# A change to a kernel

A Trainium2 kernel in Tile. Each change is traced through the code before it is run; then its result is given, and at the end why.

## The inputs

From the reference program:

~~~python
kernel_name = 'mk_seq_preln_d1_jaxref_r8_61decb'
_drawn_inputs = setup_inputs
def setup_inputs(seed: int=0):
    np.random.seed(seed)
    _w = jnp.asarray
    def _L0_attn_setup():
        import jax, jax.numpy as jnp
        import numpy as np
        import math
        NH, NKV, D = (32, 8, 128)
        def _alibi_slopes(n):
            cp2 = 2 ** math.floor(math.log2(n))
            base = 2.0 ** (-8.0 / cp2)
            slopes = base ** np.arange(1, cp2 + 1, dtype=np.float32)
            if cp2 != n:
                extra_base = 2.0 ** (-4.0 / cp2)
                extra = extra_base ** np.arange(1, 1 + 2 * (n - cp2), 2, dtype=np.float32)
                slopes = np.concatenate([slopes, extra])
            return slopes.astype(np.float32)
        key = jax.random.key(seed)
        k1, k2, k3 = jax.random.split(key, 3)
        B, S, H = (4, 128, 512)
        qkv_out = NH * D + 2 * NKV * D
        return {'hidden_states': jax.random.normal(k1, (B, S, H), jnp.float32) * 0.02, 'w_qkv': jax.random.normal(k2, (H, qkv_out), jnp.float32) * 0.02, 'w_o': jax.random.normal(k3, (NH * D, H), jnp.float32) * 0.02}
    _L0_attn_in = _L0_attn_setup()
    def _L0_ffn_setup():
        import jax, jax.numpy as jnp
        import numpy as np
        IN_F = 512
        OUT_F = 512
        N_CLUSTERS = 64
        THRESHOLD = 0.01
        TEMPERATURE = 0.1
        BATCH, SEQ = (4, 256)
        key = jax.random.key(seed)
        k1, k2, k3, k4, k5 = jax.random.split(key, 5)
        s = 1.0 / np.sqrt(IN_F)
        return {'input': jax.random.normal(k1, (BATCH, SEQ, IN_F), dtype=jnp.float32), 'weight': jax.random.normal(k2, (OUT_F, IN_F), dtype=jnp.float32) * s, 'bias': jax.random.uniform(k3, (OUT_F,), dtype=jnp.float32, minval=-s, maxval=s), 'centroids': jax.random.normal(k4, (N_CLUSTERS, IN_F), dtype=jnp.float32) * s, 'assignments': jax.random.randint(k5, (OUT_F,), 0, N_CLUSTERS, dtype=jnp.int32)}
    _L0_ffn_in = _L0_ffn_setup()
    _d = {'L0_attn_hidden_states': _L0_attn_in['hidden_states'], 'L0_attn_w_qkv': _L0_attn_in['w_qkv'], 'L0_attn_w_o': _L0_attn_in['w_o'], 'L0_ffn_weight': _L0_ffn_in['weight'], 'L0_ffn_bias': _L0_ffn_in['bias'], 'L0_ffn_centroids': _L0_ffn_in['centroids'], 'L0_ffn_assignments': _L0_ffn_in['assignments']}
    _x0 = _d['L0_attn_hidden_states']
    _d['L0_attn_hidden_states'] = jax.random.normal(jax.random.fold_in(jax.random.key(seed), 1), (8, 256, 512), dtype=_x0.dtype)
    del _x0
    return _d
def setup_inputs(seed=0):
    import zlib
    import numpy as np
    out = dict(_drawn_inputs(seed))
    spreads = {}
    factors = {'L0_ffn_bias': 3.354}
    for name, (base, spread) in spreads.items():
        noise = np.random.default_rng([zlib.crc32(name.encode()), seed]).standard_normal(out[name].shape)
        drawn = base * np.exp(spread * noise) if base else spread * noise
        out[name] = jnp.asarray(drawn.astype(out[name].dtype))
    for name, factor in factors.items():
        out[name] = (out[name] * factor).astype(out[name].dtype)
    return out
~~~

## The kernel

This version passes the check below. Parts that the changes do not touch are left out, as marked.

~~~python
import math
from contextlib import ExitStack
import numpy as np
import concourse.bass as bass
import concourse.bacc as bacc
import concourse.tile as tile
from concourse import mybir
from concourse.bass import ts
from concourse.bass_utils import run_bass_kernel_spmd
from concourse.masks import make_identity
from concourse._compat import with_exitstack
F32 = mybir.dt.float32
# ... lines 13 to 15 left out
AX = mybir.AxisListType
PSUM = bass.MemoryType.PSUM
B, S, H = 8, 256, 512
NH, NKV, D = 32, 8, 128
G = NH // NKV
NCL = 64
P = 128
NC_H = H // P
PT_TOK = 2 * S
NPAIR = B // 2
TPP = PT_TOK // P
NT = B * S // P
EPS = 1e-5
THRESHOLD = 0.01
# ... lines 30 to 35 left out
def sqrt_distances():
    k = np.arange(P)[:, None]
    q = np.arange(S)[None, :]
# ... lines 39 to 41 left out
def block_kernel(
# ... lines 43 to 48 left out
    ffn_bias: bass.AP,
    centroids_t: bass.AP,
# ... lines 51 to 53 left out
):
    nc = tc.nc
    xf = x.flatten_outer_dims()
    of = out.flatten_outer_dims()
    slopes = alibi_slopes(NH)
    ctx.enter_context(tc.manual_schedule())
    const = ctx.enter_context(tc.tile_pool(name="const", bufs=1))
    wpool = ctx.enter_context(tc.tile_pool(name="w", bufs=1))
    work = ctx.enter_context(tc.tile_pool(name="work", bufs=1))
    small = ctx.enter_context(tc.tile_pool(name="small", bufs=4))
    dram = ctx.enter_context(tc.tile_pool(name="dram", bufs=4, space=bass.MemoryType.DRAM))
    p_acc = ctx.enter_context(tc.tile_pool(name="p_acc", bufs=3, space=PSUM))
    p_long = ctx.enter_context(tc.tile_pool(name="p_long", bufs=1, space=PSUM))
    p_sc = ctx.enter_context(tc.tile_pool(name="p_sc", bufs=2, space=PSUM))
    p_tp = ctx.enter_context(tc.tile_pool(name="p_tp", bufs=1, space=PSUM))
    x2_hbm = [dram.tile([PT_TOK, H], F32, tag=f"x2_hbm{p}", name=f"x2_hbm{p}", bufs=1) for p in range(NPAIR - 2)]
    y_hbm = [dram.tile([PT_TOK, H], F32, tag=f"y_hbm{p}", name=f"y_hbm{p}", bufs=1) for p in range(NPAIR - 2)]
    alibi_hbm = [dram.tile([P, G * S], F32, tag=f"al_hbm{kv}", name=f"al_hbm{kv}", bufs=1) for kv in range(NKV)]
    sub = ALU.subtract
    gp, ve = nc.gpsimd.tensor_tensor, nc.vector.tensor_tensor
    def a_side(raw, s1, s2, s4):
        return dict(A11=raw[0], A12=raw[1], A21=raw[2], A22=raw[3], S1=s1, S2=s2, S3=raw[2], S4=s4)
    def b_side(raw, t1, t2, t4):
        return dict(B11=raw[0], B12=raw[1], B21=raw[2], B22=raw[3], T1=t1, T2=t2, T3=raw[1], T4=t4)
    def a_sums(tt, a, which="S1 S2 S3 S4"):
        for s in which.split():
            if callable(a[s]):
                a[s] = a[s]()
            if s == "S1":
                tt(a["S1"], a["A21"], a["A22"], ALU.add)
            elif s == "S2":
                tt(a["S2"], a["S1"], a["A11"], sub)
            elif s == "S3":
                tt(a["S3"], a["A11"], a["A21"], sub)
            else:
                tt(a["S4"], a["A12"], a["S2"], sub)
    def b_sums(tt, b, which="T1 T2 T3 T4"):
        for s in which.split():
# ... lines 92 to 95 left out
            elif s == "T2":
                tt(b["T2"], b["B22"], b["T1"], sub)
            elif s == "T3":
# ... lines 99 to 101 left out
    FACTORS = {1: ("A11", "B11"), 2: ("A12", "B21"), 3: ("S4", "B22"), 4: ("A22", "T4"),
               5: ("S1", "T1"), 6: ("S2", "T2"), 7: ("S3", "T3")}
    def strassen(name, tag, a, b, pairs, c, n):
        ps = {}
        def product(i, bank, first):
            mms = pairs(a[FACTORS[i][0]], b[FACTORS[i][1]])
            for j, (cols, lhsT, rhs) in enumerate(mms):
# ... lines 109 to 112 left out
        def step(i):
            if i in (1, 5):
                pool, t = (p_long, tag) if i == 1 else (p_acc, "acc")
                ps[i] = pool.tile([P, 512], F32, tag=t, name=f"ps_{name}{'ac'[i == 5]}")
            if i in (1, 6, 7, 4):
                product(i, ps[1], i == 1)
                x = c[{1: 0, 6: 1, 7: 3, 4: 2}[i]]
                nc.scalar.copy(x, like(ps[1], x))
            elif i == 2:
                bank = p_acc.tile([P, 512], F32, tag="acc", name=f"ps_{name}b")
                product(2, bank, True)
                nc.vector.tensor_add(c[0], c[0], like(bank, c[0]))
            elif i == 5:
                product(5, ps[5], True)
                nc.vector.tensor_add(c[3], c[3], like(ps[5], c[3]))
            else:
                product(3, ps[5], False)
                nc.vector.tensor_add(c[1], c[1], like(ps[5], c[1]))
        return step
    x2 = {}
    def load_x2(t):
        x2[t] = work.tile([P, H], F32, tag="x2", name=f"x2_{t}", bufs=X2_BUFS)
        nc.sync.dma_start(x2[t], xf[ts(t, P), :])
    xn_sb = {}
    wv, wk, wq, wo = {}, {}, {}, {}
    HH = H // 2
    def load_wv(p, half, behind=None):
        w = wpool.tile([P, NC_H, 512], F32, tag="wv", name="wv")
        if behind is not None:
            nc.gpsimd.tensor_copy(w[:, 0, :1], behind[:, 0, :1])
        nc.sync.dma_start(
            w, w_qkv[:, (NH + NKV) * D + half * 512 : (NH + NKV) * D + (half + 1) * 512]
            .rearrange("(c p) n -> p c n", p=P))
        wv[p, half] = [w[:, 2 * k : 2 * k + 2, ts(m, HH)] for m in range(2) for k in range(2)]
    def load_w_ffn():
        w = wpool.tile([P, NC_H, H], F32, tag="wv", name="w_ffn")
        nc.sync.dma_start(w, w_ffn_t.rearrange("(c p) n -> p c n", p=P))
        return w
    def load_wk(p, j):
        w = wpool.tile([P, NC_H, 2 * D], F32, tag="wk", name="wk")
        nc.sync.dma_start(
            w, w_qkv[:, (NH + 2 * j) * D : (NH + 2 * j + 2) * D].rearrange("(c p) n -> p c n", p=P))
        wk[p, j] = [w[:, 2 * k : 2 * k + 2, ts(m, D)] for m in range(2) for k in range(2)]
    def sum_weights(tt, blocks, at, n, which="S1 S2 S3 S4"):
        s = wpool.tile([P, 3, 2, n], F32, tag="e_t", name="e_t")
        blocks[at] = a_side(blocks[at], *(s[:, j] for j in range(3)))
        a_sums(tt, blocks[at], which)
    def load_wq(g):
        kv = g % NKV
        w = wpool.tile([P, NC_H, G * D], F32, tag="wq", name="wq", bufs=2)
        nc.sync.dma_start(
            w, w_qkv[:, kv * G * D : (kv + 1) * G * D].rearrange("(c p) n -> p c n", p=P))
        v = w.rearrange("p (k c) (e m d) -> p k c e m d", k=2, e=2, m=2)
        s = [lambda n=n, b=b: wpool.tile([P, 2, 2, D], F32, tag=f"wq_{n}", name=f"wq_{n}", bufs=b)
             for n, b in (("s1", 2), ("s2", 1), ("s4", 1))]
        wq[g] = a_side([v[:, k, :, :, m, :] for m in range(2) for k in range(2)], *s)
    def load_wo(g):
        kv = g % NKV
        w = wpool.tile([P, 2, 2, 2, HH], F32, tag="wo", name="wo", bufs=2)
        nc.sync.dma_start(
            w.rearrange("p e k n c -> p (e k) (n c)"),
            w_o[kv * G * D : (kv + 1) * G * D, :].rearrange("(h p) n -> p h n", p=P))
        t = [lambda n=n, b=b: wpool.tile([P, 2, HH], F32, tag=f"wo_{n}", name=f"wo_{n}", bufs=b)
             for n, b in (("t1", 2), ("t2", 1), ("t4", 1))]
        wo[g] = b_side([w[:, :, k, n, :] for k in range(2) for n in range(2)], *t)
    for i in range(TPP):
        load_x2(i)
    load_wk(0, 0)
    load_wq(0)
    eps = const.tile([P, 1], F32, name="eps")
    nc.gpsimd.memset(eps, EPS)
    ones = const.tile([P, P], F32, name="ones")
    nc.gpsimd.memset(ones, 1.0)
    ident = const.tile([P, P], F32, name="ident")
    make_identity(nc, ident)
    dist_sb = const.tile([P, S], F32, name="dist_sb")
    nc.gpsimd.dma_start(dist_sb, dist)
    hits_any = const.tile([P, NCL], F32, name="hits_any")
    nc.vector.memset(hits_any, 0.0)
    cent = const.tile([P, NC_H, NCL], F32, name="cent")
    bias_bc = const.tile([P, H], F32, name="bias_bc")
    def norm_stats(*tiles):
        n = len(tiles)
        mv = small.tile([P, 2, 2], F32, tag="mv", name="mv", bufs=2)[:, :n]
        for j, t in enumerate(tiles):
            stats = small.tile([P, 6], F32, tag="stats", name=f"stats_{t}")
# ... lines 199 to 215 stand in the diff
        for c in range(NC_H):
            nc.tensor.transpose(tp[:, ts(c, P)], xn[:, ts(c, P)], ident)
        copy(dst, tp.rearrange("p (c q) -> p c q", c=NC_H))
    xT = {}
    xB = {}
    def norm_tile(p, i, **kw):
        if i == 0:
            xT[p] = work.tile([P, NC_H, PT_TOK], F32, tag="xT", name="xT", bufs=2)
        t = p * TPP + i
        transpose_into(xT[p][:, :, ts(i, P)], xn_sb[t], t, **kw)
    def sum_x(p, which):
        if p in xB:
            b_sums(ve, xB[p], which)
            return
        s = work.tile([P, 3, 2, S], F32, tag="xT_t", name="xT_t")
        xB[p] = b_side([xT[p][:, 2 * k : 2 * k + 2, ts(n, S)] for k in range(2) for n in range(2)],
                       *(s[:, j] for j in range(3)))
        b_sums(ve, xB[p], which)
    kT_sb, qT_sb, v_sb = {}, {}, {}
    def project_v(p, half, i):
        if i == 0:
            v_sb[p, half] = work.tile([P, TPP, 512], F32, tag="v", name="v", bufs=2)
        v = v_sb[p, half]
        return strassen("v", "aw", wv[p, half], xB[p],
                        lambda w, x: [(slice(0, HH), x[:, c, ts(i, P)], w[:, c, :]) for c in range(2)],
                        [v[:, n * 2 + i, ts(m, HH)] for m in range(2) for n in range(2)], HH)
    def project_k(p, j):
        kT = kT_sb[p, j] = work.tile([P, 2, PT_TOK], F32, tag="kT", name="kT", bufs=2)
        return strassen("k", "aw", wk[p, j], xB[p],
                        lambda w, x: [(slice(0, S), w[:, c, :], x[:, c, :]) for c in range(2)],
                        [kT[:, m, ts(n, S)] for m in range(2) for n in range(2)], S)
    def project_q(g):
        qT = qT_sb[g] = work.tile([P, G, PT_TOK], F32, tag="qT", name="qT", bufs=2)
        v = qT.rearrange("p (e m) t -> p e m t", m=2)
        return strassen("q", "aq", wq[g], xB[g // NKV],
                        lambda w, x: [(ts(e, S), w[:, c, e, :], x[:, c, :]) for e in range(2) for c in range(2)],
                        [v[:, :, m, ts(n, S)] for m in range(2) for n in range(2)], 512)
    bias_sb = {}
    def alibi_bias(g):
        p, kv = divmod(g, NKV)
        t = bias_sb[g] = work.tile([P, G, S], F32, tag="alibi", name="alibi", bufs=2)
        if p == 0:
            for h in range(G):
                nc.gpsimd.tensor_scalar(t[:, h, :], dist_sb, -slopes[kv * G + h], None, ALU.mult)
            nc.sync.dma_start(alibi_hbm[kv], t.rearrange("p h q -> p (h q)"))
        else:
# ... lines 262 to 268 stand in the diff
        t0 = bb * S
        bias = bias_sb[g]
        if i == 0:
            s_sb[u] = work.tile([P, K0 + K1], F32, tag="s", name="s", bufs=3)
        s = s_sb[u]
        sc = p_sc.tile([P, 512], F32, tag="sc", name="sc")
        if i < 2:
            hh = 2 * i
            nc.tensor.matmul(sc, lhsT=kT[:, t0 : t0 + P], rhs=qT[:, hh : hh + 2, t0 : t0 + S],
                             start=True, stop=True)
            nc.vector.scalar_tensor_tensor(
                s[:, hh * S : (hh + 2) * S], sc, D ** -0.5,
                bias[:, hh : hh + 2, :].rearrange("p h q -> p (h q)"), ALU.mult, ALU.add)
        else:
            nc.tensor.matmul(sc, lhsT=kT[:, t0 + P : t0 + S], rhs=qT[:, :, t0 + P : t0 + S],
                             start=True, stop=True)
            nc.vector.scalar_tensor_tensor(
                s[:, K0:].rearrange("p (h q) -> p h q", h=G), sc.rearrange("p (h q) -> p h q", h=G),
                D ** -0.5, bias[:, :, :P], ALU.mult, ALU.add)
    def over_keys(s, r, which, op):
        a, b = which * J0, 2 * J0 + which * J1
        first, second = r[:, a : a + J0], r[:, b : b + J1]
        nc.vector.tensor_reduce(first, s[:, :K0].rearrange("p (j q) -> p j q", q=32), AX.X, op, apply_transpose=True)
        nc.vector.tensor_reduce(second, s[:, K0:].rearrange("p (j q) -> p j q", q=32), AX.X, op, apply_transpose=True)
        late = first.rearrange("p (h i) -> p h i", h=G)[:, :, 4:8]
# ... lines 294 to 301 stand in the diff
        for on, a, op in ((has_max, 0, ALU.max), (has_sum, J0, ALU.add)):
            if on:
                nc.vector.tensor_reduce(row[a : a + J0], tp[a : a + J0, :P].rearrange("j (c q) -> j q c", q=32),
                                        AX.X, op)
        if has_sum:
# ... lines 307 to 318 stand in the diff
        if i == 0:
            k0 = s[:, :K0].rearrange("p (h q) -> p h q", h=G)
            gp(k0, k0, mx, sub)
        else:
            k1 = s[:, K0:].rearrange("p (h q) -> p h q", h=G)
            ve(k1, k1, mx[:, :, P:], sub)
    o_sb = {}
    def attend(u, e):
        g, bb = divmod(u, 2)
        p, kv = divmod(g, NKV)
# ... lines 329 to 335 stand in the diff
            o_sb[u] = oT, a_side([oT[:, :, k, m, :] for m in range(2) for k in range(2)],
                                 *(o_s[:, j] for j in range(3)))
        oT = o_sb[u][0]
        hh = 2 * e
        av = p_acc.tile([P, 512], F32, tag="acc", name="av")
        av3 = av.rearrange("p (h q) -> p h q", h=2)
        nc.tensor.matmul(av, lhsT=v[:, i0, vc], rhs=pT[:, hh * S : (hh + 2) * S], start=True, stop=False)
        nc.tensor.matmul(av3[:, :, P:S], lhsT=v[:, i0 + 1, vc],
                         rhs=pT[:, K0 + hh * P : K0 + (hh + 2) * P].rearrange("p (h q) -> p h q", h=2),
                         start=False, stop=True)
# ... lines 346 to 352 stand in the diff
        c11, c12, c21, c22 = (x2[t + m][:, ts(n, HH)] for m in range(2) for n in range(2))
        snap = None if direct else work.tile([P, 3, HH], F32, tag="snap", name="snap")
        ps = {}
        def product(i, bank, first):
            x, y = a[FACTORS[i][0]], b[FACTORS[i][1]]
            for e in range(2):
                nc.tensor.matmul(bank[:, :HH], lhsT=x[:, e, :], rhs=y[:, e, :], start=first and e == 0,
                                 stop=e == 1, skip_group_check=True)
        def step(i):
            if i in (1, 6, 7, 4):
                if i == 1:
                    ps[1] = p_long.tile([P, 512], F32, tag="aw", name="ps_oa")
                product(i, ps[1], i == 1)
                if i == 4:
                    nc.vector.tensor_add(c21, c21, ps[1][:, :HH])
                else:
                    j, c = {1: (0, c11), 6: (1, c12), 7: (2, c22)}[i]
                    if direct:
                        nc.vector.tensor_add(c, c, ps[1][:, :HH])
                        return
                    nc.scalar.copy(snap[:, j], ps[1][:, :HH])
                    late_adds.append((c, snap[:, j]))
            elif i == 2:
                bank = p_acc.tile([P, 512], F32, tag="acc", name="ps_ob")
                product(2, bank, True)
                nc.vector.tensor_add(c11, c11, bank[:, :HH])
            else:
                if i == 5:
                    ps[5] = p_acc.tile([P, 512], F32, tag="acc", name="ps_oc")
                product(i, ps[5], i == 5)
                c = c22 if i == 5 else c12
                nc.vector.tensor_add(c, c, ps[5][:, :HH])
        return step
    def flush_adds():
        for c, s in late_adds:
# ... lines 388 to 399 stand in the diff
            nc.tensor.matmul(lg[:, :NCL], lhsT=xnT[:, c, :], rhs=cent[:, c, :],
                             start=c == 0, stop=c == NC_H - 1)
# ... lines 402 to 408 stand in the diff
    def ffn_dense(t, w_ffn):
        xnT = xnT_sb[t]
        ps = p_acc.tile([P, 512], F32, tag="acc", name="ps_f")
        for c in range(NC_H):
            nc.tensor.matmul(ps, lhsT=xnT[:, c, :], rhs=w_ffn[:, c, :],
                             start=c == 0, stop=c == NC_H - 1)
        y_sb[t] = ps
    def ffn_bias_add(t, y=None):
        if y is None:
            y = work.tile([P, H], F32, tag="y", name="y", bufs=2)
        nc.vector.tensor_add(y, y_sb[t], bias_bc)
        y_sb[t] = y
# ... lines 421 to 431 stand in the diff
        y, qsel = y_sb[t], ffn_sb[t]
        if t in SPLIT:
            nc.vector.tensor_scalar(y, y, qsel, None, ALU.mult)
        else:
            nc.vector.scalar_tensor_tensor(y, y, qsel, x2[t], ALU.mult, ALU.add)
        if p < NPAIR - 2:
            stores.append((y_hbm[p][ts(i, P), :], y))
            stores.append((x2_hbm[p][ts(i, P), :], x2[t]))
    NG = NPAIR * NKV
    NU = 2 * NG
    SPP = 2 * NKV
    onehot = const.tile([NCL, H], F32, name="onehot")
    def load_assignments():
        asg = work.tile([NCL, H], I32, tag="y", name="asg", bufs=2)
        nc.sync.dma_start(asg, assignments.partition_broadcast(NCL))
        return asg
    def onehot_of_columns(asg):
        wrap = work.tile([NCL, H], F32, tag="y", name="wrap", bufs=2)
        nc.vector.tensor_copy(onehot, asg)
        nc.vector.tensor_scalar(wrap, onehot, 0.0, float(NCL), ALU.is_lt, ALU.mult)
        nc.vector.tensor_add(onehot, onehot, wrap)
        nc.vector.tensor_scalar(onehot, onehot, 0.0, float(NCL - 1), ALU.max, ALU.min)
        cid_i = const.tile([NCL, 1], I32, name="cid_i")
        nc.gpsimd.iota(cid_i, pattern=[[0, 1]], base=0, channel_multiplier=1)
# ... lines 456 to 462 stand in the diff
    for i in range(14):
        nc.tensor.matmul(tp1[:, :P], lhsT=ones, rhs=ones, start=True, stop=True)
    found01 = norm_stats(0, 1)
    normalise(found01)
    found23 = norm_stats(2, 3)
    norm_tile(0, 0)
    sum_x(0, "")
# ... lines 470 to 490 stand in the diff
    w_ffn = None
# ... lines 492 to 497 stand in the diff
        p, kv = divmod(g, NKV)
        slot = u % SPP
        own, old, out_ = u < NU, 0 < u <= NU, u >= 2
        more_q, more_p = own and g + 1 < NG, own and p + 1 < NPAIR
        r = small.tile([P, 2 * (J0 + J1)], F32, tag="r", name="r", bufs=2) if own or old else None
        nothing = lambda i: None
        if own:
            scores(u, 0)
            scores(u, 1)
# ... lines 507 to 513 stand in the diff
            e = project_v(p, slot // 8, bb)
        elif own and slot in (3, 7, 11):
            e = project_k(p, (slot + 1) // 4)
        elif more_p and slot == 15:
            e = project_k(p + 1, 0)
        if more_q:
            if bb == 0:
                q = project_q(g + 1)
            qq = q
        ww = {}
        def w(*steps):
            for i in steps:
                if out_:
                    if i == 1:
                        ww[0] = project_out(u - 2)
                    ww[0](i)
        t_ffn = None
# ... lines 531 to 548 stand in the diff
            t_norm = (p + 1) * TPP + 2 * (slot - 10)
        elif own and p > 0 and slot in (2, 4) and p < NPAIR - 1:
# ... lines 551 to 568 stand in the diff
            if old:
                nc.scalar.activation(s_sb[u - 1], s_sb[u - 1], AF.Exp)
        def sum_old():
            if old:
                over_keys(s_sb[u - 1], r, 1, ALU.add)
        alone = NU - 2 <= u < NU
        def rows_max():
            if alone:
                over_quadrants(u, r, True, False)
        def rows():
# ... lines 579 to 586 stand in the diff
                sum_x(p + 1, "T1 T2")
        def av(i):
            if out_:
                attend(u - 2, i)
                if i == 1:
                    a_sums(gp, o_sb[u - 2][1])
        def x(i):
            if more_p and slot in (11, 12):
                norm_tile(p + 1, 2 * (slot - 11) + i)
# ... lines 596 to 618 stand in the diff
        if bb == 0:
            if own and g + 2 < NG:
                load_wq(g + 2)
            if more_q:
                alibi_bias(g + 1)
                a_sums(gp, wq[g + 1], "S4")
            if slot in (2, 6, 10) and own or more_p and slot == 14:
                sum_weights(gp, wk, (p + (slot == 14), (slot + 2) // 4 % 4), D)
        else:
            if own and g + 2 < NG:
                a_sums(gp, wq[g + 2], "S1 S2 S3")
            if own:
                b_sums(gp, wo[g], "T1 T3")
            if more_q:
                load_wo(g + 1)
        if own and slot in (0, 4, 8):
            load_wk(p, slot // 4 + 1)
        if more_p and slot == 12:
            load_wk(p + 1, 0)
        if own and slot == 1 and 0 < p < NPAIR - 1 or u == NU - 6:
            w_ffn = load_w_ffn()
        if own and slot == (6 if 0 < p < NPAIR - 1 else 4):
            load_wv(p, 1)
        if more_p and slot == 10:
            load_wv(p + 1, 0)
        if more_p and slot == 8:
            for i in range(TPP):
                load_x2((p + 1) * TPP + i)
        if u == 2:
            asg = load_assignments()
        if u == NU - 3:
            y_late = work.tile([P, TPP, H], F32, tag="v", name="y_late", bufs=2)
        if u == NU - 1:
            for i, (tag, pool) in enumerate((("xT", work), ("wq", wpool))):
                both = []
                for hbm in (x2_hbm[i], y_hbm[i]):
                    t = pool.tile([P, TPP, H], F32, tag=tag, name=f"back_{tag}", bufs=2)
                    nc.sync.dma_start(t, hbm.rearrange("(i p) h -> p i h", p=P))
                    both.append(t)
# ... lines 658 to 702 stand in the diff
        "w_qkv": np.ascontiguousarray(inputs["L0_attn_w_qkv"]),
        "w_o": np.ascontiguousarray(inputs["L0_attn_w_o"]),
        "w_ffn_t": np.ascontiguousarray(np.asarray(inputs["L0_ffn_weight"]).T),
        "ffn_bias": np.ascontiguousarray(inputs["L0_ffn_bias"]),
        "centroids_t": np.ascontiguousarray(np.asarray(inputs["L0_ffn_centroids"]).T),
        "assignments": np.ascontiguousarray(inputs["L0_ffn_assignments"]),
        "dist": sqrt_distances(),
    }
    nc = bacc.Bacc("TRN2", target_bir_lowering=False, num_devices=1)
    args = [
        nc.dram_tensor(f"in_{name}", a.shape, mybir.dt.from_np(a.dtype), kind="ExternalInput").ap()
        for name, a in arrays.items()
    ]
    args.append(nc.dram_tensor("out_0", (B, S, H), F32, kind="ExternalOutput").ap())
    with tile.TileContext(nc) as tc:
        block_kernel(tc, *args)
    r = run_bass_kernel_spmd(nc, [{f"in_{name}": a for name, a in arrays.items()}], core_ids=[0])
    return r.results[0]["out_0"]
~~~

## The check

Each version is built for the chip and then run in the instruction-level simulator with its race detector on. The run must end, and the outputs must be finite and agree with the reference within bounds. A version can fail by a data race, a semaphore race, a deadlock, NaN or inf, wrong values, a read of memory that it has not written, or a refusal by the build. The simulator fills memory that was never written with NaN and refuses most reads of bytes that still belong to an earlier tile. Tile gives a tile its slot at its first write; tiles of one tag take their slots in the order in which the code first writes them, while other ready work may be reordered; a deadlock over slots is found when the kernel is built.

## Change 1, to the kernel above

~~~diff
--- before.py
+++ after.py
@@ -199,17 +199,24 @@
             nc.vector.bn_stats(stats, x2[t])
             nc.vector.bn_aggr(mv[:, j], stats)
         return mv, tiles
-    def normalise(found, tags=("xn", "xn")):
+    def norm_root(found):
         mv, tiles = found
-        n = len(tiles)
-        rstd = small.tile([P, 2], F32, tag="rstd", name="rstd", bufs=2)[:, :n]
+        rstd = small.tile([P, 2], F32, tag="rstd", name="rstd", bufs=2)[:, : len(tiles)]
         nc.scalar.activation(rstd, mv[:, :, 1], AF.Sqrt, bias=eps)
+        return mv, tiles, rstd
+    def norm_scale(found):
+        mv, tiles, rstd = found
         nc.vector.reciprocal(rstd, rstd)
-        shift = small.tile([P, 2], F32, tag="shift", name="shift", bufs=2)[:, :n]
+        shift = small.tile([P, 2], F32, tag="shift", name="shift", bufs=2)[:, : len(tiles)]
         nc.vector.scalar_tensor_tensor(shift, mv[:, :, 0], -1.0, rstd, ALU.mult, ALU.mult)
+        return tiles, rstd, shift
+    def norm_write(found, tags=("xn", "xn")):
+        tiles, rstd, shift = found
         for j, t in enumerate(tiles):
             xn = xn_sb[t] = work.tile([P, H], F32, tag=tags[j], name=f"xn_{t}", bufs=2)
             nc.scalar.activation(xn, x2[t], AF.Identity, bias=shift[:, j : j + 1], scale=rstd[:, j : j + 1])
+    def normalise(found, tags=("xn", "xn")):
+        norm_write(norm_scale(norm_root(found)), tags)
     def transpose_into(dst, xn, t, tp=None, copy=nc.scalar.copy):
         if tp is None:
             tp = p_tp.tile([P, 512], F32, tag="tp", name=f"tpx_{t}")
@@ -262,7 +269,7 @@
             nc.sync.dma_start(t.rearrange("p h q -> p (h q)"), alibi_hbm[kv])
     K0, K1 = G * S, G * P
     J0, J1 = K0 // 32, K1 // 32
-    s_sb, r_sb, bc_sb = {}, {}, {}
+    s_sb, inv_sb, bc_sb = {}, {}, {}
     def scores(u, i):
         g, bb = divmod(u, 2)
         qT, kT = qT_sb[g], kT_sb[g // NKV, g % NKV // 2][:, g % 2, :]
@@ -294,8 +301,6 @@
         nc.vector.tensor_tensor(late, late, second.rearrange("p (h i) -> p h i", h=G), op)
     def over_quadrants(u, r, has_max, has_sum):
         lo, hi = (0 if has_max else J0), (2 * J0 if has_sum else J0)
-        if not has_max and u >= NU:
-            nc.vector.memset(r[:, :J0], 0.0)
         tp = p_tp.tile([P, 512], F32, tag="tp", name="tp_r")
         nc.tensor.transpose(tp[:hi, :P], r[:, :hi], ident)
         row = small.tile([2 * J0, 32], F32, tag="row", name="row", bufs=2)
@@ -307,12 +312,14 @@
             nc.vector.reciprocal(row[J0:], row[J0:])
         hbm = dram.tile([2 * J0, 32], F32, tag="row_hbm", name="row_hbm")
         nc.sync.dma_start(hbm[lo:hi], row[lo:hi])
-        if u not in bc_sb:
-            bc_sb[u] = work.tile([P, 2, G, S], F32, tag="bc", name="bc")
-        bc = bc_sb[u]
         for on, i in ((has_max, 0), (has_sum, 1)):
             if on:
-                nc.sync.dma_start(bc[:, i].rearrange("p h q -> p (h q)"),
+                if i == 0 or u == 0:
+                    bc_sb[u] = work.tile([P, 2, G, S], F32, tag="bc", name="bc")
+                to = bc_sb[min(u, NU - 1)][:, i if u < NU else 0]
+                if i == 1:
+                    inv_sb[u - 1] = to
+                nc.sync.dma_start(to.rearrange("p h q -> p (h q)"),
                                   hbm[ts(i, J0)].rearrange("j q -> (j q)").partition_broadcast(P))
     def subtract_max(u, i):
         s, mx = s_sb[u], bc_sb[u][:, 0]
@@ -329,7 +336,7 @@
         v = v_sb[p, kv // 4]
         vc = ts(kv % 4, D)
         i0 = bb * 2
-        pT, inv = s_sb[u], bc_sb[u + 1][:, 1]
+        pT, inv = s_sb[u], inv_sb[u]
         if e == 0:
             oT = work.tile([P, 2, 2, 2, P], F32, tag="oT", name="oT")
             o_s = work.tile([P, 3, 2, P], F32, tag="o_s", name="o_s")
@@ -346,7 +353,7 @@
         ve(oT[:, e].rearrange("p k m q -> p k (m q)"), av3, inv[:, hh : hh + 2, :], ALU.mult)
     late_adds = []
     def project_out(u):
-        direct = u >= NU - 2
+        direct = u == NU - 1
         g, bb = divmod(u, 2)
         a, b = o_sb[u][1], wo[g]
         t = g // NKV * TPP + bb * 2
@@ -388,12 +395,12 @@
             gp(c, c, s, ALU.add)
         late_adds.clear()
     y_sb, xnT_sb, stores = {}, {}, []
-    def ffn_transpose(t, tag="xnT", tp=None):
+    def ffn_transpose(t, tag="xnT", **kw):
         xnT_sb[t] = work.tile([P, NC_H, P], F32, tag=tag, name=f"xnT_{tag}")
-        transpose_into(xnT_sb[t], xn_sb[t], t, tp)
+        transpose_into(xnT_sb[t], xn_sb[t], t, **kw)
     ffn_sb = {}
     SPLIT = (1, 2, 3)
-    def ffn_clusters(t):
+    def ffn_logits(t):
         xnT = xnT_sb[t]
         lg = p_sc.tile([P, 512], F32, tag="sc", name="lg")
         for c in range(NC_H):
@@ -402,7 +409,10 @@
         nmax = small.tile([P, 1], F32, tag="cmax", name="cmax")
         nc.vector.tensor_reduce(nmax, lg[:, :NCL], AX.X, ALU.max, negate=True)
         nc.vector.tensor_scalar(nmax, nmax, 1.0 / TEMPERATURE, None, ALU.mult)
-        e = small.tile([P, NCL], F32, tag="e", name="e", bufs=2)
+        ffn_sb[t] = lg, nmax
+    def ffn_exp(t):
+        lg, nmax = ffn_sb[t]
+        e = small.tile([P, NCL], F32, tag="e", name="e", bufs=3)
         esum = small.tile([P, 1], F32, tag="esum", name="esum")
         nc.scalar.activation(e, lg[:, :NCL], AF.Exp, bias=nmax, scale=1.0 / TEMPERATURE, accum_out=esum)
         ffn_sb[t] = e, esum
@@ -421,11 +431,11 @@
     def ffn_hits(t):
         e, esum = ffn_sb[t]
         nc.vector.reciprocal(esum, esum)
-        hits = small.tile([P, NCL], F32, tag="hits", name="hits", bufs=1)
-        nc.vector.tensor_scalar(hits, e, esum, THRESHOLD, ALU.mult, ALU.is_gt)
+        nc.vector.tensor_scalar(e, e, esum, THRESHOLD, ALU.mult, ALU.is_gt)
+        nc.vector.tensor_tensor(hits_any, hits_any, e, ALU.max)
+    def ffn_qsel(t):
         qsel = small.tile([P, 1], F32, tag="qsel", name="qsel")
-        nc.vector.tensor_reduce(qsel, hits, AX.X, ALU.max)
-        nc.vector.tensor_tensor(hits_any, hits_any, hits, ALU.max)
+        nc.vector.tensor_reduce(qsel, ffn_sb[t][0], AX.X, ALU.max)
         ffn_sb[t] = qsel
     def ffn_end(t):
         p, i = divmod(t, TPP)
@@ -456,7 +466,7 @@
         cid = const.tile([NCL, 1], F32, name="cid")
         nc.vector.tensor_copy(cid, cid_i)
         nc.vector.tensor_scalar(onehot, onehot, cid, None, ALU.is_equal)
-    warm = small.tile([P, 1], F32, tag="esum", name="warm")
+    warm = small.tile([P, 1], F32, tag="qsel", name="warm")
     nc.scalar.activation(warm, eps, AF.Sqrt)
     tp1 = p_sc.tile([P, 512], F32, tag="sc", name="tpx_1")
     tp2 = p_sc.tile([P, 512], F32, tag="sc", name="tpx_2")
@@ -470,21 +480,22 @@
     normalise(found23, tags=("y", "y"))
     norm_tile(0, 1, tp=tp1, copy=nc.vector.tensor_copy)
     alibi_bias(0)
-    sum_weights(gp, wk, (0, 0), D)
+    sum_weights(gp, wk, (0, 0), D, "S1")
+    load_wv(0, 0, wk[0, 0]["S1"])
+    a_sums(gp, wk[0, 0], "S2 S3 S4")
     a_sums(gp, wq[0], "S1 S2")
+    load_wq(1)
+    load_wo(0)
+    nc.sync.dma_start(cent, centroids_t.rearrange("(c p) n -> p c n", p=P))
+    nc.sync.dma_start(bias_bc, ffn_bias.partition_broadcast(P))
     k, q = project_k(0, 0), project_q(0)
     k(1)
     norm_tile(0, 2, tp=tp2, copy=nc.vector.tensor_copy)
     k(2)
     norm_tile(0, 3)
-    load_wv(0, 0, wk[0, 0]["S1"])
-    load_wq(1)
-    load_wo(0)
-    nc.sync.dma_start(cent, centroids_t.rearrange("(c p) n -> p c n", p=P))
-    nc.sync.dma_start(bias_bc, ffn_bias.partition_broadcast(P))
     sum_x(0, "T1 T2 T3 T4")
     a_sums(gp, wq[0], "S3 S4")
-    q(1), k(6), q(2), k(7), k(5), k(4), k(3), q(6), q(7), q(5)
+    q(1), q(2), k(6), k(7), k(5), k(4), k(3), q(6), q(7), q(5)
     sum_weights(ve, wv, (0, 0), HH, "S1 S2")
     q(4), q(3)
     a_sums(gp, wq[1], "S1 S2 S3")
@@ -492,6 +503,7 @@
     y_late = None
     back = []
     last = NT - TPP
+    first_late = last - TPP
     found = None
     for u in range(NU + 2):
         g, bb = divmod(u, 2)
@@ -507,7 +519,7 @@
         flush_adds()
         if bb == 0 and g >= 1:
             b_sums(gp, wo[g - 1], "T2 T4")
-        if old:
+        if 0 < u < NU:
             subtract_max(u - 1, 0)
         e, qq = nothing, nothing
         if own and slot in (0, 1, 8, 9):
@@ -531,18 +543,20 @@
         if own and 3 <= slot < 7 and 0 < p < NPAIR - 1:
             t_ffn = (p - 1) * TPP + slot - 3
         if u >= NU - 2:
-            t_ffn = (NPAIR - 2) * TPP + u - (NU - 2)
+            t_ffn = first_late + u - (NU - 2)
         def f(part):
             if t_ffn is not None:
                 if part == 0:
                     ffn_transpose(t_ffn)
                 elif part == 1:
-                    ffn_clusters(t_ffn)
+                    ffn_logits(t_ffn)
+                    ffn_exp(t_ffn)
                     ffn_dense(t_ffn, w_ffn)
                 elif part == 2:
-                    ffn_bias_add(t_ffn, y_late[:, t_ffn % TPP, :] if t_ffn // TPP == NPAIR - 2 else None)
+                    ffn_bias_add(t_ffn, y_late[:, t_ffn % TPP, :] if t_ffn >= first_late else None)
                 else:
                     ffn_hits(t_ffn)
+                    ffn_qsel(t_ffn)
                     ffn_end(t_ffn)
         t_norm = None
         if more_p and slot in (10, 11):
@@ -551,18 +565,18 @@
             t_norm = (p - 1) * TPP + slot - 2
         elif u in (NU - 3, NU - 1):
             t_norm = (NPAIR - 2) * TPP + u - (NU - 3)
-        def stats():
+        def norm(part):
             nonlocal found
             if t_norm is not None:
-                found = norm_stats(t_norm, t_norm + 1)
+                found = (lambda _: norm_root(norm_stats(t_norm, t_norm + 1)), norm_scale, norm_write)[part](found)
         def max_and_old():
-            if own:
-                scores(u, 2)
-                over_keys(s_sb[u], r, 0, ALU.max)
+            scores(u, 2)
+            over_keys(s_sb[u], r, 0, ALU.max)
             if old:
                 subtract_max(u - 1, 1)
             if own and slot in (0, 8):
                 a_sums(ve, wv[p, slot // 8], "S3 S4")
+        def more_sums():
             if more_p and slot == 14:
                 sum_x(p + 1, "T3 T4")
         def exp_old():
@@ -579,8 +593,7 @@
             over_quadrants(u, r, own and not alone, old)
         def behind_rows():
             f(3)
-            if t_norm is not None:
-                normalise(found)
+            norm(1)
             if own and (slot == 7 or slot == 15 and more_p):
                 sum_weights(ve, wv, (p, 1) if slot == 7 else (p + 1, 0), HH, "S1 S2")
             if more_p and slot == 13:
@@ -596,23 +609,34 @@
         if u == 4:
             onehot_of_columns(asg)
         if bb == 0 and own:
-            qq(1), e(1), max_and_old(), e(2), f(0), av(0), e(6), exp_old(), av(1), rows_max(), f(1), e(7), qq(2)
-            f(2), stats(), e(5), e(4), qq(6), e(3), x(0), w(1), x(1), sum_old(), w(5, 6), qq(7), w(2)
+            qq(1), e(1), max_and_old(), e(2), f(0), av(0), e(6), exp_old(), av(1), more_sums(), rows_max(), f(1), e(7), qq(2)
+            f(2), norm(0), e(5), e(4), qq(6), e(3), x(0), w(1), x(1), sum_old(), w(5, 6), qq(7), w(2)
             rows() if old else over_quadrants(u, r, True, False)
-            behind_rows(), w(7, 3, 4)
+            behind_rows(), w(7, 3), norm(2), w(4)
+        elif u < NU - 1:
+            e(1), qq(4), e(2), max_and_old(), f(0), e(6), av(0), exp_old(), e(7), av(1), f(1), e(5), qq(5)
+            f(2), norm(0), e(4), e(3), x(0), w(1), x(1), sum_old(), w(5, 6), qq(3), w(2)
+            rows(), behind_rows(), w(7, 3), norm(2), w(4)
         elif own:
-            e(1), qq(4), e(2), max_and_old(), f(0), e(6), av(0), exp_old(), e(7), av(1), rows_max(), f(1), e(5), qq(5)
-            f(2), stats(), e(4), e(3), x(0), w(1), x(1), sum_old(), w(5, 6), qq(3), w(2)
-            rows(), behind_rows(), w(7, 3, 4)
+            max_and_old(), f(0), av(0), exp_old(), av(1), rows_max(), f(1)
+            f(2), norm(0), w(1), sum_old(), w(5, 6, 2)
+            rows(), subtract_max(u, 0), subtract_max(u, 1)
+            f(3), norm(1), w(7)
+            nc.scalar.activation(s_sb[u], s_sb[u], AF.Exp)
+            w(3), norm(2), w(4)
         elif bb == 0:
-            max_and_old(), exp_old(), f(0), av(0), av(1), w(1, 2), sum_old(), f(1), rows(), f(2), f(3), w(6, 5, 3, 7, 4)
+            sum_old(), f(0), av(0), av(1), rows(), f(1), w(1, 5), f(2), w(6, 2, 7, 3, 4), f(3)
+        else:
+            av(0), f(0), av(1), f(1)
             normalise(norm_stats(last, last + 1), tags=("y", "y"))
-        else:
-            f(0), f(1), av(0), av(1), f(2), f(3)
+            w(1), f(2), w(2, 5, 6)
             ffn_transpose(last)
-            w(1, 2, 6, 5, 3)
-            found = norm_stats(last + 2)
-            w(7, 4)
+            w(3)
+            found = norm_root(norm_stats(last + 2))
+            w(7)
+            ffn_logits(last)
+            w(4)
+            f(3)
         for dst, src in stores:
             nc.sync.dma_start(dst, src)
         stores.clear()
@@ -658,45 +682,61 @@
                 back.append(both)
             y_last = [work.tile([P, 2, H], F32, tag=tag, name=f"y_{tag}", bufs=2) for tag in ("kT", "alibi")]
     y_of = lambda i: y_last[i // 2][:, i % 2, :]
-    ffn_clusters(last), ffn_dense(last, w_ffn)
-    normalise(found)
+    norm_write(norm_scale(found))
+    ffn_dense(last, w_ffn)
     ffn_transpose(last + 1, "snap")
     normalise(norm_stats(last + 3))
-    ffn_bias_add(last, y_of(0)), ffn_hits(last)
-    ffn_clusters(last + 1), ffn_dense(last + 1, w_ffn)
-    ffn_transpose(last + 2)
-    ffn_end(last)
-    tp = p_acc.tile([P, 512], F32, tag="acc", name="tpx_late")
-    ffn_transpose(last + 3, "o_s", tp)
-    ffn_clusters(last + 2)
-    ffn_bias_add(last + 1, y_of(1)), ffn_hits(last + 1)
-    ffn_clusters(last + 3)
-    ffn_hits(last + 2), ffn_hits(last + 3)
+    ffn_exp(last)
+    ffn_logits(last + 1)
+    ffn_exp(last + 1)
+    ffn_transpose(last + 2, copy=nc.vector.tensor_copy)
+    ffn_dense(last + 1, w_ffn)
+    ffn_transpose(last + 3, "o_s", tp=p_acc.tile([P, 512], F32, tag="acc", name="tpx_late"), copy=nc.vector.tensor_copy)
+    ffn_logits(last + 2)
+    ffn_exp(last + 2)
+    ffn_logits(last + 3)
+    ffn_exp(last + 3)
+    ffn_bias_add(last, y_of(0))
+    for i in range(4):
+        ffn_hits(last + i)
     ffn_dense(last + 2, w_ffn)
     cnt = p_tp.tile([P, 512], F32, tag="tp", name="cnt")
     nc.tensor.matmul(cnt[:NCL, :P], lhsT=hits_any, rhs=ones, start=True, stop=True)
     csel = work.tile([NCL, P], F32, tag="oT", name="csel")
     nc.vector.tensor_scalar(csel, cnt[:NCL, :P], 0.0, None, ALU.is_gt)
-    rsel = p_acc.tile([P, 512], F32, tag="acc", name="rsel")
+    rsel = p_tp.tile([P, 512], F32, tag="tp", name="rsel")
     nc.tensor.matmul(rsel, lhsT=csel, rhs=onehot, start=True, stop=True)
     ffn_dense(last + 3, w_ffn)
+    for i in range(4):
+        ffn_qsel(last + i)
+    ffn_bias_add(last + 1, y_of(1))
     rsel_sb = work.tile([P, H], F32, tag="s", name="rsel_sb", bufs=3)
     nc.scalar.copy(rsel_sb, rsel)
+    for i in (2, 3):
+        gp_y = y_of(i)
+        nc.gpsimd.tensor_scalar(gp_y, bias_bc, ffn_sb[last + i], None, ALU.mult)
+        gp(gp_y, gp_y, x2[last + i], ALU.add)
     for t in SPLIT:
         xt, yt = back[0][0][:, t, :], back[0][1][:, t, :]
         gp(yt, yt, rsel_sb, ALU.mult)
         gp(xt, xt, yt, ALU.add)
-        nc.sync.dma_start(of[ts(t, P), :], xt)
-    ffn_end(last + 1)
-    for n, t in enumerate(t for t in range(NT) if t not in SPLIT):
+        nc.gpsimd.dma_start(of[ts(t, P), :], xt)
+    n = 0
+    for t in range(NT):
+        if t in SPLIT:
+            continue
         p, i = divmod(t, TPP)
-        xt, yt = (back[p][0][:, i, :], back[p][1][:, i, :]) if p < NPAIR - 2 else (x2[t], y_sb[t])
-        if t == last:
-            ffn_bias_add(last + 3, y_of(3)), ffn_end(last + 3)
-        if n == 2:
-            ffn_bias_add(last + 2, y_of(2)), ffn_end(last + 2)
+        if t >= last + 2:
+            nc.vector.scalar_tensor_tensor(y_of(i), y_sb[t], ffn_sb[t], y_of(i), ALU.mult, ALU.add)
+        elif t >= last:
+            ffn_end(t)
+        if p < NPAIR - 2:
+            xt, yt = back[p][0][:, i, :], back[p][1][:, i, :]
+        else:
+            xt, yt = x2[t], y_of(i) if t >= last else y_sb[t]
         nc.vector.copy_predicated(xt, rsel.bitcast(I32), yt)
-        (nc.sync if t % 2 == 0 else nc.scalar).dma_start(of[ts(t, P), :], xt)
+        (nc.sync if n % 2 == 0 else nc.scalar).dma_start(of[ts(t, P), :], xt)
+        n += 1
 def kernel(**inputs):
     arrays = {
         "x": np.ascontiguousarray(inputs["L0_attn_hidden_states"]),
~~~

### Trace

1. Hunks in order.
 - `normalise` is split into `norm_root`, `norm_scale` and `norm_write` (tags rstd, shift, xn/y).
 - `r_sb` becomes `inv_sb`. `over_quadrants` loses its memset of `r[:, :J0]`. Allocation of `bc` (bufs=1) moves, and for u = NU the sums go into `bc_sb[NU-1][:, 0]`.
 - `attend` reads `inv_sb[u]`. `direct` holds only for u == NU-1.
 - `ffn_clusters` is split into `ffn_logits` and `ffn_exp`; tag `e` goes from 2 to 3 buffers and tag `hits` is gone. `ffn_hits` writes in place into e, and `ffn_qsel` reads e.
 - `warm` takes tag qsel. Prologue loads move earlier.
 - The loop's schedule is rewritten for u = NU-1, NU and NU+1.
 - The tail is rewritten: `rsel` moves from p_acc to p_tp, GpSimd adds bias·qsel + x2, and `y_of` is used in the final loop.

2. Normalisation split. `norm(0)` gives (mv, tiles, rstd), `norm(1)` gives (tiles, rstd, shift), and `norm(2)` writes xn. At u = NU-1 the order is `norm(0)`, `norm(1)`, `norm(2)`. At u = NU, `t_norm` is None, so nothing is called. The tail calls `norm_write(norm_scale(found))` on the root taken at u = NU+1. In between, the rstd tag (2 buffers) is allocated by nothing else. Every stage has its producer.

3. Prologue. `sum_weights(gp, wk, (0, 0), D, "S1")` writes S1 before `load_wv(0, 0, wk[0, 0]["S1"])` reads `behind[:, 0, :1]`. S2 to S4 follow before `k(6)`, `k(7)` and `k(3)`. `q(2)` needs A12 and B21, which are raw blocks. B21 covers tokens 0..255, chunks 2 and 3, or the other pairing by n; all four `norm_tile` calls precede `q(1)` anyway. The `k` order 1, 2, 6, 7, 5, 4, 3 keeps 5 before 3 and 1 before 6. No fault there.

4. Constants: G = 4, K0 = 4·256 = 1024, K1 = 512, J0 = 32, J1 = 16, so `r` is [P, 96]. NG = 32 and NU = 64.

5. `bc` at the first trips. At u = 0 only the max is on: `bc_sb[0]` is allocated and half 0 filled. At u = 1, i = 0 allocates `bc_sb[1]`; i = 1 fills half 1 and sets `inv_sb[0]`. The single slot was last read by `subtract_max(0, ·)`, earlier in the iteration. At u = 2, `attend(0, ·)` reads `inv_sb[0]` before `rows()` allocates `bc_sb[2]`. That order holds on a middle trip too.

6. `bc` at the last trips.
 - u = 62 is `alone`: `rows_max()` allocates `bc_sb[62]` after `av(1)`, and `rows()` fills half 1 as `inv_sb[61]`.
 - u = 63: `subtract_max(62, ·)` and the `attend(61, ·)` reads precede `rows_max()`, which allocates `bc_sb[63]`. `rows()` then sets `inv_sb[62]`, and `subtract_max(63, ·)` and Exp run inside the trip.
 - u = 64: `to = bc_sb[63][:, 0]`, whose maxima are already consumed; `inv_sb[63]` is set. `attend(62, ·)` reads half 1, a different half.
 - u = 65 reads `inv_sb[63]`. The guard `0 < u < NU` avoids a second subtraction.

7. What does the transpose in `over_quadrants` read at u = 64, now that the memset is gone? The call is `over_quadrants(64, r, False, True)`, since `own` is false. So `lo = 32` and `hi = 64`, and `nc.tensor.transpose(tp[:hi, :P], r[:, :hi], ident)` reads columns 0..63 of `r`. The lower bound `lo` is not used in that read.

8. Who writes columns 0..31 of this `r`? It is a fresh tile of that trip: `r = small.tile([P, 2 * (J0 + J1)] ...) if own or old`, and `old` is true at u = 64. The branch `elif bb == 0:` runs `sum_old()`, which is `over_keys(s_sb[63], r, 1, ALU.add)`. With which = 1, a = 32 and b = 64 + 16 = 80. It writes `r[:, 32:64]` and `r[:, 80:96]`, and `late` lies inside `first`. `max_and_old()` is no longer called on this trip and would have written nothing there anyway without `own`. The only writer of `r[:, 0:32]` at u >= NU was the deleted `nc.vector.memset(r[:, :J0], 0.0)`.

9. Does anything close this? Tag `r` has two slots, so the bytes hold the maxima of the `r` of trip 62, an earlier tile. Results from rows 0..31 of `tp` are not used later, since the sum path takes rows from J0 on, so values would survive. The read itself still covers 128 partitions × 32 columns the tile never wrote. The stated simulator refuses most reads of an earlier tile's bytes. On trips u < 64 the maxima are written first: u = 62 and 63 call `over_keys(..., 0, ALU.max)` into the same `r`. The finding is confined to u = 64.

10. Slots of `e` in the tail. `ffn_exp` runs for last, last+1, last+2 and last+3 before any `ffn_hits`, with three slots. The fourth e needs the slot of e(last), whose last reader is `ffn_qsel(last)`. In code order that follows `ffn_hits(last+3)`, which needs the fourth e. Strict VectorE code order would deadlock at build. `ffn_qsel(last)` itself needs only `ffn_hits(last)`, so once that is done it is ready work that may be issued ahead of the blocked `ffn_hits(last+3)`. How `manual_schedule` limits that reordering is not printed; the deadlock stays possible rather than certain.

11. PSUM in the tail. `cnt` and `rsel` share tag tp (1 buffer); `csel` reads `cnt` before the `rsel` matmul and no transpose follows. acc goes ps_f(last), ps_f(last+1), tpx_late, ps_f(last+2), ps_f(last+3). Three slots suffice, because `ffn_bias_add(last)` frees one and the transpose copy another. `y_sb[last+2]` and `y_sb[last+3]` stay in PSUM, one PSUM tensor input per VectorE instruction, which matches the Trainium skill's page on PSUM.

12. Arithmetic. For last+2 and last+3, `gp_y` = bias·qsel + x2, then ps·qsel + gp_y, equal to (ps + bias)·qsel + x2. GpSimd touches only SBUF here: `bias_bc`, qsel, x2, `y_of`. `ffn_end(last)` and `ffn_end(last+1)` come after their bias adds.

13. `project_out`. For u = 62, `direct` is false, and `flush_adds()` at u = 65 lands its adds before `norm_stats(last, last+1)`. For u = 63, steps 1, 2, 5, 6, 3 finish c11 and c12 before `norm_stats(last + 2)`, and 7, 4 finish the second row tile before `last + 3`. The sums come out right.

14. Weighing. The values look right. By the printed lines, the transpose at u = 64 reads `r[:, :32]` unwritten on every schedule. The `e` slots could stop the build earlier, but only if ready VectorE work may not pass a blocked one. The forecast is a refused read of bytes still belonging to an earlier tile, with a slot deadlock as the main alternative.

Verdict before the run: it reads memory that it has not written, or goes out of bounds (chance of passing: 14 in 100).

### Result

The version deadlocked.

~~~text
DeadlockException: Deadlock detected!
Tile e_8600 (needed by I-8602, InstActivation from kernel.py::417) is waiting for a slot of tag 'e' (without tag= or offset=, a tile's tag is its name) of pool 'small' (bufs=3); all of that tag's slots are held by e_8548, e_8559, e_8589.
If the tiles on a line above must be live at the same time, raise bufs= for their tag or give some of them another tag.
  line 757, in kernel: with tile.TileContext(nc) as tc:
~~~

## Trying a fix

Step 10: `e_8600`, taken by `ffn_exp(last + 3)`, is the fourth live `e` against `bufs=3`; `e_8548` frees only at `ffn_qsel(last)`, which must move ahead and needs no space. Steps 7 to 9 name what may be a second fault, still hidden: `r[:, :J0]` gets its memset back.

~~~diff
--- before.py
+++ after.py
@@ -302,4 +302,6 @@
     def over_quadrants(u, r, has_max, has_sum):
         lo, hi = (0 if has_max else J0), (2 * J0 if has_sum else J0)
+        if not has_max and u >= NU:
+            nc.vector.memset(r[:, :J0], 0.0)
         tp = p_tp.tile([P, 512], F32, tag="tp", name="tp_r")
         nc.tensor.transpose(tp[:hi, :P], r[:, :hi], ident)
@@ -696,7 +698,8 @@
     ffn_exp(last + 2)
     ffn_logits(last + 3)
+    ffn_hits(last), ffn_qsel(last)
     ffn_exp(last + 3)
     ffn_bias_add(last, y_of(0))
-    for i in range(4):
+    for i in range(1, 4):
         ffn_hits(last + i)
     ffn_dense(last + 2, w_ffn)
@@ -708,5 +711,5 @@
     nc.tensor.matmul(rsel, lhsT=csel, rhs=onehot, start=True, stop=True)
     ffn_dense(last + 3, w_ffn)
-    for i in range(4):
+    for i in range(1, 4):
         ffn_qsel(last + i)
     ffn_bias_add(last + 1, y_of(1))
~~~

With tile `last` finished first, only two `e` tiles are live when the fourth is written, so three slots suffice. The memset writes all that the transpose at u = 64 reads outside the sums. Neither edit adds a buffer. The four `qsel` and four `esum` tiles fit their default four slots, and the three `acc` slots suffice by count. The remaining risk is a fault in the rewritten last trips or in left-out lines, which the build deadlock kept from being run. Chance of passing: 84 in 100.

The patched version passed the check.

The pass confirms that the fourth `e` gets its slot; the patched version was not run on a chip. Finishing `ffn_hits(last)` and `ffn_qsel(last)` first cures the fault for the check, and gives up the grouping of all four `ffn_hits` and all four `ffn_qsel` calls that the change had made; tiles 1 to 3 of the last four stay grouped. The memset takes back one deletion. "a second fault, still hidden" rests on the printed lines and on the check's stated rule about most reads of an earlier tile's bytes. Rows 0..31 of `tp` are unused, so the memset changes no result.

## Why change 1 failed

A tile of a tag with every slot held needs the last access of an earlier one to finish first; under `tc.manual_schedule()` that access must not stand behind work that needs the waiting tile. The rule comes from the code and the message, though the message names slots and waiter, not the leg through VectorE's order.

Before the change `ffn_hits` thresholded `e` into `hits`, was its last reader, and came before the next-but-one `ffn_clusters`, so two slots were enough.

On a chip. The build stops while the instructions are being ordered, so no program exists and nothing reaches a chip.

The trace in hindsight. Step 10 found the cycle and then let it go: "it is ready work that may be issued ahead of the blocked `ffn_hits(last+3)`" was the assumption, and the step itself noted that the limits of such reordering were not printed. The printed `ctx.enter_context(tc.manual_schedule())` was a reason to doubt it. The message shows that no `e` slot was freed.

Steps 8 and 9 are right that nothing writes columns 0..31 of `r` at u = 64, and that the values survive: column j of `r` reaches only row j of `tp`, and rows 0..31 are not used. The aside in step 8, that `max_and_old()` would have written nothing there without `own`, rests on a guard that only the code before the change has: the change takes the `if own:` off its `scores` and `over_keys` calls. The refusal that steps 9 and 14 forecast is borne out by no run: the failing build never reached that read, and the patched version writes those columns first.

Step 14 saw that the slots could stop the build earlier, yet ranked the refused read first; that ranking rested on the assumption of step 10.

To carry over. When a change moves a tile's last reader later or groups the writes of one tag, count the tiles written before the first of them is released. If that exceeds `bufs`, under a manual schedule treat it as a deadlock when the reader that would free a slot stands behind a consumer of the waiting tile in its engine's order.
